# A change to a kernel

A Trainium2 kernel in Tile for eight cores. Each change is traced through the code before it is run; then its result is given, and at the end why.

## The inputs

From the reference program:

~~~python
kernel_name = 'mk_sandwich_d2_jaxref_r8_40702d'
~~~

The reference program's inputs, by name, type and shape, before any split over the cores:

~~~text
L0_attn_hidden_states: bfloat16 [2, 512, 256]
L0_attn_Wq: bfloat16 [256, 2048]
L0_attn_Wk: bfloat16 [256, 2048]
L0_attn_Wv: bfloat16 [256, 2048]
L0_attn_Wo: bfloat16 [2048, 256]
L0_attn_bo: bfloat16 [256]
L0_ffn_router_w: bfloat16 [256, 8]
L0_ffn_gate_w: bfloat16 [8, 256, 256]
L0_ffn_up_w: bfloat16 [8, 256, 256]
L0_ffn_down_w: bfloat16 [8, 256, 256]
L0_ffn_shared_gate_w: bfloat16 [256, 256]
L0_ffn_shared_up_w: bfloat16 [256, 256]
L0_ffn_shared_down_w: bfloat16 [256, 256]
L1_attn_Wqkv: bfloat16 [256, 384]
L1_attn_bqkv: bfloat16 [384]
L1_attn_Wo: bfloat16 [256, 256]
L1_attn_bo: bfloat16 [256]
L1_ffn_router_w: bfloat16 [256, 8]
L1_ffn_gate_w: bfloat16 [8, 256, 256]
L1_ffn_up_w: bfloat16 [8, 256, 256]
L1_ffn_down_w: bfloat16 [8, 256, 256]
L1_ffn_shared_gate_w: bfloat16 [256, 256]
L1_ffn_shared_up_w: bfloat16 [256, 256]
L1_ffn_shared_down_w: bfloat16 [256, 256]
~~~

## The kernel

This version passes the check below.

~~~python
from concourse import mybir
import concourse.bass as bass
from contextlib import ExitStack
F32 = mybir.dt.float32
BF = mybir.dt.bfloat16
FH = mybir.dt.float16
ALU = mybir.AluOpType
ACT = mybir.ActivationFunctionType
ET = mybir.EngineType
G = [list(range(8))]
EPS = 1e-5
KVS = 1.0 / 16.0
def input_shard_spec():
    hs = ("core_b", "hbm")
    return {
        "L0_attn_hidden_states": ("core_a", None, None),
        "L0_attn_Wk": (None, hs),
        "L0_attn_Wv": (None, hs),
    }
def kernel(tc, ins, outs):
    with tc.manual_schedule(engines={ET.PE, ET.Activation, ET.DVE, ET.Pool}):
        body(tc, ins, outs)
def body(tc, ins, outs):
    nc = tc.nc
    V, S, T, P, SY = nc.vector, nc.scalar, nc.tensor, nc.gpsimd, nc.sync
    with ExitStack() as ctx:
        cst = ctx.enter_context(tc.sbuf_pool(name="cst", bufs=1))
        hp_ = ctx.enter_context(tc.sbuf_pool(name="hp", bufs=3))
        def ct(name, shape, dt=FH):
            return cst.tile(shape, dt, name=name)
        pool = {}
        def pt_(name="pa"):
            return pool["p"].tile([128, 512], F32, name=name, tag="r", bufs=pool["n"])
        def keep(name):
            return pool["p"].tile([128, 512], F32, name=name, tag="k" + name, bufs=1)
        x = ins["L0_attn_hidden_states"]
        xb = ct("xb", [128, 4, 256], BF)
        xr = x[0].rearrange("(t p) d -> p t d", p=128)
        SY.dma_start(out=xb[:, 0:2], in_=xr[:, 0:2])
        wkv = ct("wkv", [128, 2, 1024], BF)
        S.dma_start(out=xb[:, 2:4], in_=xr[:, 2:4])
        SY.dma_start(out=wkv[:, :, 0:512], in_=ins["L0_attn_Wk"].rearrange("(k p) n -> p k n", p=128))
        S.dma_start(out=wkv[:, :, 512:1024], in_=ins["L0_attn_Wv"].rearrange("(k p) n -> p k n", p=128))
        wq = ct("wq", [128, 2, 2048], BF)
        SY.dma_start(out=wq[:], in_=ins["L0_attn_Wq"].rearrange("(k p) n -> p k n", p=128))
        wo = ct("wo", [128, 16, 256], BF)
        rwb = ct("rwb", [128, 4, 8], BF)
        for i, L in enumerate(("L0", "L1")):
            SY.dma_start(out=rwb[:, 2 * i:2 * i + 2], in_=ins[L + "_ffn_router_w"].rearrange("(k p) n -> p k n", p=128))
        wqkv = ct("wqkv", [128, 2, 384], BF)
        SY.dma_start(out=wqkv[:], in_=ins["L1_attn_Wqkv"].rearrange("(k p) n -> p k n", p=128))
        SY.dma_start(out=wo[:], in_=ins["L0_attn_Wo"].rearrange("(k p) n -> p k n", p=128))
        brow = ct("brow", [128, 896], BF)
        def load_ffn(L):
            w = {}
            gu = ct(L + "gu", [128, 9, 2, 2, 256], BF)
            dn = ct(L + "dn", [128, 9, 2, 256], BF)
            SY.dma_start(out=gu[:, 8, 0], in_=ins[L + "_ffn_shared_gate_w"].rearrange("(k p) n -> p k n", p=128))
            SY.dma_start(out=gu[:, 8, 1], in_=ins[L + "_ffn_shared_up_w"].rearrange("(k p) n -> p k n", p=128))
            SY.dma_start(out=dn[:, 8], in_=ins[L + "_ffn_shared_down_w"].rearrange("(k p) n -> p k n", p=128))
            for e in range(8):
                for q, nm in ((0, "gate"), (1, "up")):
                    SY.dma_start(out=gu[:, e, q], in_=ins[L + "_ffn_%s_w" % nm][e].rearrange("(k p) n -> p k n", p=128))
                SY.dma_start(out=dn[:, e], in_=ins[L + "_ffn_down_w"][e].rearrange("(k p) n -> p k n", p=128))
            w["gu"], w["dn"] = gu, dn
            return w
        zer = ct("zer", [128, 512], BF)
        V.memset(zer[:], 0.0)
        identf = ct("identf", [128, 128], F32)
        P.memset(identf[:], 0.0)
        P.affine_select(out=identf[:], in_=identf[:], compare_op=ALU.not_equal, fill=1.0, base=0,
                        pattern=[[-1, 128]], channel_multiplier=1)
        junk = ct("junk", [128, 8], F32)
        S.activation(out=junk[:], in_=zer[:, 0:8], func=ACT.Silu)
        mhalf = ct("mhalf", [128, 8], F32)
        V.memset(mhalf[:], -0.5)
        phalf = ct("phalf", [128, 1], F32)
        V.memset(phalf[:], 0.5)
        blk4 = ct("blk4", [128, 4], BF)
        V.memset(blk4[:], 0.0)
        for j in range(4):
            V.memset(blk4[32 * j:32 * j + 32, j:j + 1], 1.0)
        one1 = ct("one1", [128, 1], BF)
        V.memset(one1[:], 1.0)
        stt = ct("stt", [128, 13, 3, 6], F32)
        V.memset(stt[:, :, 1, :], 0.0)
        V.memset(stt[:, :, 1, 2:3], 256 * EPS)
        va = ct("va", [128, 4, 4, 2, 65])
        V.memset(va[:, :, :, :, 64:65], 1.0)
        pid_v = V.partition_id()
        ident = ct("ident", [128, 128])
        nident = ct("nident", [128, 128])
        V.tensor_scalar(out=nident[:], in0=identf[:], scalar1=-1.0, scalar2=None, op0=ALU.mult)
        V.tensor_copy(ident[:], identf[:])
        hident = ct("hident", [128, 128])
        identb = ct("identb", [128, 128], BF)
        P.tensor_copy(identb[:], identf[:])
        P.memset(brow[:], 0.0)
        iota8 = ct("iota8", [128, 8], F32)
        P.iota(iota8[:], pattern=[[1, 8]], base=0, channel_multiplier=0, allow_small_or_imprecise_dtypes=True)
        stA = ExitStack()
        pool["p"] = stA.enter_context(tc.psum_pool(name="psA", bufs=1))
        pool["n"] = 5
        pool["w"] = "w"
        def warm(n, dep=None, cols=512):
            w = pool["p"].tile([128, 512], F32, name="warm", tag=pool["w"], bufs={"r": pool["n"], "w": 1, "gu0": 3}[pool["w"]])
            for i in range(n):
                T.matmul(out=w[0:128 if dep is None else dep.shape[1], 0:cols], lhsT=zer[:, 0:128] if dep is None else dep,
                         rhs=zer[:, 0:cols], start=True, stop=True)
        warm(8)
        si = [0]
        def ln_stats(src, nm, pw=True):
            i = si[0]
            si[0] += 1
            V.bn_stats(out=stt[:, i, 0, :], in_=src)
            mv = ct(nm + "mv", [128, 2], F32)
            V.bn_aggr(out=mv[:], in_=stt[:, i, 0:2])
            rs = ct(nm + "rs", [128, 1], F32)
            P.tensor_tensor(out=rs[:], in0=mv[:, 1:2], in1=mhalf[:, 0:1], op=ALU.pow)
            return mv, rs
        def transp(dst, src_tiles, eng, nm, dt=FH, idn=None):
            pt = pt_("pt" + nm)
            pv = pt[:].bitcast(dt) if dt != F32 else pt[:]
            n = len(src_tiles)
            for i, s_ in enumerate(src_tiles):
                T.transpose(out=pv[:, i * 128:(i + 1) * 128], in_=s_, identity=(idn or ident)[:])
            if eng is S:
                S.copy(out=dst, in_=pv[:, 0:n * 128])
            else:
                V.tensor_copy(dst, pv[:, 0:n * 128])
        own = pid_v % 4
        b4 = (pid_v // 4) * 4
        mvA = ct("mvA", [128, 4, 2], F32)
        rsA = ct("rsA", [128, 4], F32)
        xn = ct("xn", [128, 4, 256])
        xT = ct("xT", [128, 4, 2, 128])
        def bn(t):
            V.bn_stats(out=stt[:, t, 0, :], in_=xb[:, t])
        def agg(t):
            V.bn_aggr(out=mvA[:, t], in_=stt[:, t, 0:2])
            if t == 0:
                V.tensor_scalar(out=xn[:, t], in0=xb[:, t], scalar1=mvA[:, t, 0:1], scalar2=None, op0=ALU.subtract)
            else:
                S.activation(out=xn[:, t], in_=xb[:, t], func=ACT.Identity, scale=-1.0, bias=mvA[:, t, 0:1])
            if t % 2:
                P.tensor_tensor(out=rsA[:, t - 1:t + 1], in0=mvA[:, t - 1:t + 1, 1], in1=mhalf[:, 0:2], op=ALU.pow)
        si[0] = 4
        bn(0)
        agg(0)
        bn(1)
        bn(2)
        agg(1)
        bn(3)
        agg(2)
        agg(3)
        ka = ct("ka", [128, 4, 512])
        pkk = [keep("pkk0"), keep("pkk1")]
        pool["n"] = 5
        def trA(t):
            pt = pt_("ptA")
            for k in range(2):
                T.matmul(out=pt[:, k * 128:k * 128 + 128], lhsT=xn[:, t, k * 128:k * 128 + 128], rhs=(nident if t else ident)[:], start=True, stop=True)
            dst = xT[:, t].rearrange("p k n -> p (k n)")
            if t in (1, 2):
                V.tensor_copy(dst, pt[:, 0:256])
            else:
                S.copy(out=dst, in_=pt[:, 0:256])
        def kvproj(t):
            pk = pt_("pk")
            pvs = [pt_("pv")] if t < 3 else [pt_("pv"), pt_("pv")]
            n = 512 // len(pvs)
            for dk in range(2):
                T.matmul(out=pk[:], lhsT=xT[:, t, dk], rhs=wkv[:, dk, 0:512], start=dk == 0, stop=dk == 1)
            for i, p in enumerate(pvs):
                for dk in range(2):
                    T.matmul(out=p[:, 0:n], lhsT=xT[:, t, dk], rhs=wkv[:, dk, 512 + i * n:512 + (i + 1) * n], start=dk == 0, stop=dk == 1)
            S.activation(out=ka[:, t], in_=pk[:], func=ACT.Relu, scale=rsA[:, t:t + 1])
            for i, p in enumerate(pvs):
                dst = va[:, t, i * n // 128:(i + 1) * n // 128, :, 0:64]
                src = p[:, 0:n].rearrange("p (h a w) -> p h a w", a=2, w=64)
                if i:
                    S.activation(out=dst, in_=src, func=ACT.Copy, scale=rsA[:, t:t + 1])
                else:
                    V.tensor_scalar(out=dst, in0=src, scalar1=rsA[:, t:t + 1], scalar2=None, op0=ALU.mult)
        def kvmm(t):
            for h in range(4):
                T.matmul(out=pkk[h // 2][:, (h % 2) * 130:(h % 2) * 130 + 130], lhsT=ka[:, t, h * 128:(h + 1) * 128],
                         rhs=va[:, t, h].rearrange("p a w -> p (a w)"),
                         start=(t == 0 and h % 2 == 0), stop=t == 3, skip_group_check=True)
        SY.dma_start(out=brow[0:1, 0:256], in_=ins["L0_attn_bo"].rearrange("(o n) -> o n", o=1))
        SY.dma_start(out=brow[0:1, 256:640], in_=ins["L1_attn_bqkv"].rearrange("(o n) -> o n", o=1))
        SY.dma_start(out=brow[0:1, 640:896], in_=ins["L1_attn_bo"].rearrange("(o n) -> o n", o=1))
        e0 = ct("e0", [128, 128], BF)
        P.memset(e0[:], 0.0)
        P.memset(e0[0:1], 1.0)
        onesm = ct("onesm", [128, 128], F32)
        P.memset(onesm[:], 1.0 / 256)
        wqp = ct("wqp", [128, 2, 2, 4, 128], BF)
        wkp = ct("wkp", [128, 2, 2, 128], BF)
        bqp = ct("bqp", [128, 2, 4, 128], BF)
        bkp = ct("bkp", [128, 2, 128], BF)
        for t_ in (wqp, wkp, bqp, bkp):
            P.memset(t_[:], 0.0)
        sel = ct("sel", [64, 32, 64], BF)
        for k in range(2):
            sl = slice(32 * k, 32 * k + 32)
            P.tensor_copy(sel[sl], identf[sl, sl].unsqueeze(2).to_broadcast([32, 32, 64]))
        rwf = {}
        rw0 = {}
        mvo = ct("mvo", [128, 2], F32)
        V.tensor_copy(mvo[:], mvA[:, bass.ds(own, 1)].rearrange("p s n -> p (s n)"))
        nx0 = ct("nx0", [128, 256], F32)
        V.tensor_scalar(out=nx0[:], in0=xb[:, bass.ds(own, 1)].rearrange("p s n -> p (s n)"), scalar1=mvo[:, 0:1], scalar2=-1.0,
                        op0=ALU.subtract, op1=ALU.mult)
        clipA = ct("clipA", [128, 1], F32)
        P.tensor_tensor(out=clipA[:], in0=mvo[:, 1:2], in1=phalf[:], op=ALU.pow)
        P.tensor_scalar(out=clipA[:], in0=clipA[:], scalar1=1e-6 * KVS, scalar2=None, op0=ALU.mult)
        vx0 = ct("vx0", [128, 1], F32)
        P.tensor_scalar(out=vx0[:], in0=mvo[:, 1:2], scalar1=1.0, scalar2=None, op0=ALU.add)
        trA(0)
        trA(1)
        kvproj(0)
        trA(2)
        kvproj(1)
        trA(3)
        kvmm(0)
        kvproj(2)
        kvmm(1)
        kvproj(3)
        kvmm(2)
        xTo = ct("xTo", [128, 256])
        V.tensor_copy(xTo[:], xT[:, bass.ds(own, 1)].rearrange("p s k n -> p (s k n)"))
        kvmm(3)
        pay = ct("pay", [128, 4, 65])
        kvall = ct("kvall", [128, 8, 260])
        for b in range(2):
            for hh in range(2):
                src = pkk[b][64 * hh:64 * hh + 64, 0:260].rearrange("p (h w) -> p h w", w=130)[:, :, 65 * hh:65 * hh + 65]
                dst = pay[64 * hh:64 * hh + 64, 2 * b:2 * b + 2]
                if b == 0:
                    V.tensor_scalar(out=dst, in0=src, scalar1=KVS, scalar2=None, op0=ALU.mult)
                else:
                    S.mul(out=dst, in_=src, mul=KVS)
        with tc.collective(replica_groups=G, shared_outs=[kvall[:]], sems=1) as cc:
            inc = cc.remote_dma_broadcast_einops(kvall[:], pay[:].rearrange("p h w -> p (h w)"),
                                                 remote_sem=cc.sems[0], repeat="R p f -> S p R f")
            cc.wait_inc(cc.sems[0], inc, acquire=[kvall[:]])
        nxT = {}
        def transpose_nx(nx, nm, pt, eng):
            nxT[nm] = ct(nm + "nxT", [128, 2, 128], F32)
            for k in range(2):
                T.transpose(out=pt[:, k * 128:k * 128 + 128], in_=nx[:, k * 128:k * 128 + 128], identity=identf[:])
            f = nxT[nm][:].rearrange("p k n -> p (k n)")
            if eng is S:
                S.copy(out=f, in_=pt[:, 0:256])
            else:
                V.tensor_copy(f, pt[:, 0:256])
        def logits(xt, L, pl):
            for dk in range(2):
                T.matmul(out=pl[:, 0:8], lhsT=xt[:, dk], rhs=rwf[L][:, dk], start=dk == 0, stop=dk == 1)
        qT = ct("qT", [128, 16, 128])
        for i, L in enumerate(("L0", "L1")):
            rw0[L] = ct(L + "rw0", [128, 2, 8], F32)
            V.tensor_scalar(out=rw0[L][:], in0=rwb[:, 2 * i:2 * i + 2], scalar1=0.5, scalar2=None, op0=ALU.mult)
        lx = {"L0": ct("lx0", [128, 8], F32), "L1": ct("lx1", [128, 8], F32)}
        for i in range(4):
            if i == 1:
                transpose_nx(nx0, "L0", pt_("ptx"), S)
                pr = pt_("pr")
                for li, L in enumerate(("L0", "L1")):
                    for dk in range(2):
                        T.matmul(out=pr[:, 8 * li:8 * li + 8], lhsT=onesm[:], rhs=rw0[L][:, dk], start=dk == 0, stop=dk == 1)
                for li, L in enumerate(("L0", "L1")):
                    rwf[L] = ct(L + "rwf", [128, 2, 8], F32)
                    V.tensor_tensor(out=rwf[L][:], in0=rw0[L][:], in1=pr[:, 8 * li:8 * li + 8].unsqueeze(1).to_broadcast([128, 2, 8]),
                                    op=ALU.subtract)
            if i == 3:
                plx = pt_("plx")
                logits(nxT["L0"], "L0", plx)
            pq = pt_("pq")
            for k in range(4):
                c = i * 4 + k
                for dk in range(2):
                    T.matmul(out=pq[:, k * 128:(k + 1) * 128], lhsT=wq[:, dk, c * 128:(c + 1) * 128],
                             rhs=xTo[:, dk * 128:dk * 128 + 128], start=dk == 0, stop=dk == 1)
            dst = qT[:, 4 * i:4 * i + 4].rearrange("p a b -> p (a b)")
            if i % 2:
                V.tensor_scalar(out=dst, in0=pq[:], scalar1=0.0, scalar2=None, op0=ALU.max)
            else:
                S.activation(out=dst, in_=pq[:], func=ACT.Relu)
        kvs = ct("kvs", [128, 16, 65])
        V.tensor_copy(kvs[:].rearrange("p h w -> p (h w)"), kvall[:, bass.ds(b4, 4)].rearrange("p s f -> p (s f)"))
        V.tensor_scalar(out=hident[:], in0=identf[:], scalar1=0.5, scalar2=None, op0=ALU.mult)
        V.tensor_copy(lx["L0"][:], plx[:, 0:8])
        for dk in range(2):
            for v in range(2):
                P.tensor_copy(wqp[:, dk, v].rearrange("p r (j d) -> p r j d", d=32)[:, :, :, 0:8],
                              wqkv[:, dk, 0:256].rearrange("p (j v r d) -> p v r j d", v=2, r=4, d=8)[:, v])
                P.tensor_copy(wkp[:, dk, v].rearrange("p (j d) -> p j d", d=32)[:, :, 0:8],
                              wqkv[:, dk, 256:320].rearrange("p (j v d) -> p v j d", v=2, d=8)[:, v])
        for v in range(2):
            P.tensor_copy(bqp[0:1, v].rearrange("p r (j d) -> p r j d", d=32)[:, :, :, 0:8],
                          brow[0:1, 256:512].rearrange("p (j v r d) -> p v r j d", v=2, r=4, d=8)[:, v])
            P.tensor_copy(bkp[0:1, v].rearrange("p (j d) -> p j d", d=32)[:, :, 0:8],
                          brow[0:1, 512:576].rearrange("p (j v d) -> p v j d", v=2, d=8)[:, v])
        W0 = load_ffn("L0")
        wo1 = ct("wo1", [128, 2, 256], BF)
        SY.dma_start(out=wo1[:], in_=ins["L1_attn_Wo"].rearrange("(k p) n -> p k n", p=128))
        W1 = load_ffn("L1")
        pn = [keep("pkk0"), keep("pkk1")]
        for c in range(16):
            for hh in range(2):
                sl = slice(64 * hh, 64 * hh + 64)
                T.matmul(out=pn[hh][:, c:c + 1], lhsT=qT[sl, c], rhs=kvs[sl, c, 64:65], start=True, stop=True)
        num = [pt_("num") for b in range(4)]
        for c in range(16):
            for hh in range(2):
                sl = slice(64 * hh, 64 * hh + 64)
                T.matmul(out=num[c // 4][sl, (c % 4) * 128:(c % 4) * 128 + 128], lhsT=kvs[sl, c, 0:64], rhs=qT[sl, c], start=True, stop=True)
        nrm = ct("nrm", [128, 16, 2], F32)
        nrb = ct("nrb", [128, 2, 32], BF)
        for hh in range(2):
            V.tensor_scalar(out=nrm[:, :, hh], in0=pn[hh][:, 0:16], scalar1=clipA[:], scalar2=None, op0=ALU.max)
        V.reciprocal(nrm[:], nrm[:])
        nrf = nrm[:].rearrange("p c h -> p (c h)")
        V.tensor_copy(nrb[:, 0], nrf)
        V.tensor_tensor(out=nrb[:, 1], in0=nrf, in1=nrb[:, 0], op=ALU.subtract)
        pnT = pt_("pnT")
        pnv = pnT[:].bitcast(BF)
        T.transpose(out=pnv[0:64, 0:128], in_=nrb[:].rearrange("p a h -> p (a h)"), identity=identb[:])
        nT = ct("nT", [64, 128], BF)
        V.tensor_copy(nT[:], pnv[0:64, 0:128])
        oT = ct("oT", [128, 16, 128])
        rBs = ct("rBs", [128, 4, 512], F32)
        for b in range(4):
            rB = keep("pkk%d" % (b - 1)) if b in (1, 2) else pt_("rB")
            for i in range(4):
                T.matmul(out=rB[:, i * 128:i * 128 + 128], lhsT=sel[:, 8 * b + 2 * i:8 * b + 2 * i + 2].rearrange("k h d -> k (h d)"),
                         rhs=nT[:], start=True, stop=True)
            S.copy(out=rBs[:, b], in_=rB[:])
            V.tensor_tensor(out=oT[:, 4 * b:4 * b + 4].rearrange("p c t -> p (c t)"), in0=num[b][:], in1=rBs[:, b], op=ALU.mult)
        pw = [keep("pkk0"), keep("pkk1")]
        for f in range(2):
            T.matmul(out=pw[f][:, 0:128], lhsT=e0[:], rhs=brow[:, f * 128:f * 128 + 128], start=True, stop=False)
        for c in range(16):
            for f in range(2):
                T.matmul(out=pw[f][:, 0:128], lhsT=oT[:, c], rhs=wo[:, c, f * 128:f * 128 + 128], start=False, stop=c == 15)
        bq8 = ct("bq8", [128, 2, 4], F32)
        bk2 = ct("bk2", [128, 2], F32)
        bv = ct("bv", [128, 64], F32)
        def gut(q):
            return pool["p"].tile([128, 512], F32, name="gu%d" % q, tag="gu%d" % q, bufs=3 - q)
        def bias_mm():
            pbq = gut(0)
            for v in range(2):
                for r in range(4):
                    T.matmul(out=pbq[:, v * 4 + r:v * 4 + r + 1], lhsT=bqp[:, v, r], rhs=e0[:, 0:1], start=True, stop=True)
                T.matmul(out=pbq[:, 8 + v:9 + v], lhsT=bkp[:, v], rhs=e0[:, 0:1], start=True, stop=True)
            T.matmul(out=pbq[:, 16:80], lhsT=e0[:], rhs=brow[:, 576:640], start=True, stop=True)
            return pbq
        def bias_copy(pbq):
            V.tensor_copy(bq8[:].rearrange("p v r -> p (v r)"), pbq[:, 0:8])
            V.tensor_copy(bk2[:], pbq[:, 8:10])
            V.tensor_copy(bv[:], pbq[:, 16:80])
        def residual(pws, nx, vx, nm, L=None, al=None, fill=(0, 0)):
            i = si[0]
            si[0] += 1
            mv = ct(nm + "mv", [128, 2], F32)
            rs = ct(nm + "rs", [128, 1], F32)
            cp = ct(nm + "cp", [128, 256], F32)
            q = ct(nm + "q", [128, 1], F32)
            u = ct(nm + "u", [128, 1], F32)
            scr = ct(nm + "scr", [128, 256], F32)
            c2 = ct(nm + "c2", [128, 1], F32)
            npw = ct(nm + "npw", [128, 256], F32)
            if L:
                for h in range(2):
                    V.bn_stats(out=stt[:, i, 2 * h, :], in_=pws[h])
                    S.copy(out=cp[:, 128 - 128 * h:256 - 128 * h], in_=pws[1 - h])
                V.bn_aggr(out=mv[:], in_=stt[:, i])
                src = cp[:]
            else:
                V.bn_stats(out=stt[:, i, 0, :], in_=pws[0])
                V.bn_aggr(out=mv[:], in_=stt[:, i, 0:2])
                src = pws[0]
            P.tensor_tensor(out=rs[:], in0=mv[:, 1:2], in1=mhalf[:, 0:1], op=ALU.pow)
            V.reciprocal(q[:], mv[:, 1:2])
            V.scalar_tensor_tensor(out=scr[:], in0=src, scalar=-2.0 / 256, in1=nx[:], op0=ALU.mult, op1=ALU.mult, accum_out=c2[:])
            V.scalar_tensor_tensor(out=u[:], in0=q[:], scalar=-EPS, in1=vx[:], op0=ALU.mult, op1=ALU.add)
            S.activation(out=npw[:], in_=src, func=ACT.Identity, scale=-1.0, bias=mv[:, 0:1])
            if L:
                warm(fill[0])
                pt = al[0]("ptl")
                pT = ct(nm + "pT", [128, 2, 128], F32)
                for k in (1, 0):
                    T.transpose(out=pt[:, k * 128:k * 128 + 128], in_=cp[:, k * 128:k * 128 + 128], identity=identf[:])
                S.copy(out=pT[:].rearrange("p k n -> p (k n)"), in_=pt[:, 0:256])
                warm(fill[1])
                pl = al[1]("pll")
                logits(pT, L, pl)
            v2 = ct(nm + "v2", [128, 1], F32)
            V.scalar_tensor_tensor(out=v2[:], in0=rs[:], scalar=c2[:], in1=u[:], op0=ALU.mult, op1=ALU.add)
            rs2 = ct(nm + "rs2", [128, 1], F32)
            P.tensor_tensor(out=rs2[:], in0=v2[:], in1=mhalf[:, 0:1], op=ALU.pow)
            xh = ct(nm + "xh", [128, 256])
            V.scalar_tensor_tensor(out=xh[:], in0=npw[:], scalar=rs[:], in1=nx[:], op0=ALU.mult, op1=ALU.add)
            l8 = None
            if L:
                l8 = ct(nm + "l8", [128, 8], F32)
                V.scalar_tensor_tensor(out=l8[:], in0=pl[:, 0:8], scalar=rs[:], in1=lx[L][:], op0=ALU.mult, op1=ALU.subtract)
            vn = ct(nm + "vn", [128, 1], F32)
            P.tensor_scalar(out=vn[:], in0=v2[:], scalar1=1.0, scalar2=None, op0=ALU.add)
            nxn = ct(nm + "nx", [128, 256], F32)
            P.tensor_scalar(out=nxn[:], in0=npw[:], scalar1=rs[:], scalar2=None, op0=ALU.mult)
            P.tensor_tensor(out=nxn[:], in0=nxn[:], in1=nx[:], op=ALU.add)
            return xh, nxn, rs2, vn, l8
        def moe(res, W, L, last=False, a="", py=None):
            xh, _, rs2, _, l8 = res
            py = keep("py") if py is None else py
            m8 = ct(a + L + "m8", [128, 8], F32)
            V.max(out=m8[:], in_=l8[:])
            if L == "L0":
                pbq = bias_mm()
            th = ct(a + L + "th", [128, 1], F32)
            S.activation(out=th[:], in_=m8[:, 0:1], func=ACT.Tanh, scale=rs2[:])
            dr = ct(a + L + "dr", [128, 128])
            V.tensor_scalar(out=dr[:], in0=nident[:], scalar1=rs2[:], scalar2=None, op0=ALU.mult)
            ix = ct(a + L + "ix", [128, 8], mybir.dt.uint32)
            V.max_index(out=ix[:], in_max=m8[:], in_values=l8[:])
            ixf = ct(a + L + "ixf", [128, 1], F32)
            V.tensor_copy(ixf[:], ix[:, 0:1])
            pxb = gut(1)
            for dk in range(2):
                T.matmul(out=pxb[:, dk * 128:dk * 128 + 128], lhsT=xh[:, dk * 128:dk * 128 + 128], rhs=dr[:], start=True, stop=True)
            xTb = ct(a + L + "xTb", [128, 2, 128])
            S.copy(out=xTb[:].rearrange("p k n -> p (k n)"), in_=pxb[:, 0:256])
            dsc = ct(a + L + "dsc", [128, 128])
            V.scalar_tensor_tensor(out=dsc[:], in0=dr[:], scalar=th[:], in1=dr[:], op0=ALU.mult, op1=ALU.add)
            mask = ct(a + L + "mask", [128, 8])
            V.tensor_scalar(out=mask[:], in0=iota8[:], scalar1=ixf[:], scalar2=None, op0=ALU.is_equal)
            pxs = gut(1)
            for dk in range(2):
                T.matmul(out=pxs[:, dk * 128:dk * 128 + 128], lhsT=xh[:, dk * 128:dk * 128 + 128], rhs=dsc[:], start=True, stop=True)
            xsT = ct(a + L + "xsT", [128, 2, 128])
            V.tensor_copy(xsT[:].rearrange("p k n -> p (k n)"), pxs[:, 0:256])
            M = ct(a + L + "M", [128, 8, 128])
            first = [True]
            pg = {}
            def gu(e, q):
                xt = xTb if e == 8 else xsT
                pg[e, q] = gut(q)
                for f in range(2):
                    for dk in range(2):
                        T.matmul(out=pg[e, q][:, f * 128:f * 128 + 128],
                                 lhsT=W["gu"][:, e, q, dk, f * 128:f * 128 + 128],
                                 rhs=xt[:, dk], start=dk == 0, stop=dk == 1)
            def silu(e):
                sg = hp_.tile([128, 2, 128], FH, name="sg", tag="sg")
                S.activation(out=sg[:].rearrange("p f t -> p (f t)"), in_=pg[e, 0][:, 0:256], func=ACT.Silu, scale=1.0 if e == 8 else 0.5)
                return sg
            def msk(e, sg):
                sm = hp_.tile([128, 2, 128], FH, name="sm", tag="sm")
                V.tensor_tensor(out=sm[:], in0=sg[:], in1=M[:, e].unsqueeze(1).to_broadcast([128, 2, 128]), op=ALU.mult)
                return sm
            def hid(e, sm):
                h = hp_.tile([128, 2, 128], FH, name="h", tag="h")
                if e == 7:
                    for f in range(2):
                        V.tensor_tensor(out=h[:, f], in0=pg[e, 1][:, f * 128:f * 128 + 128], in1=sm[:, f], op=ALU.mult)
                else:
                    V.tensor_tensor(out=h[:].rearrange("p f t -> p (f t)"), in0=pg[e, 1][:, 0:256],
                                    in1=sm[:].rearrange("p f t -> p (f t)"), op=ALU.mult)
                return h
            def down(e, hm):
                for f in range(2):
                    T.matmul(out=py[:, 0:256], lhsT=hm[:, f], rhs=W["dn"][:, e, f], start=first[0], stop=(e == 7 and f == 1))
                    first[0] = False
            def masks(i):
                pm = pt_("pm")
                for e in range(4):
                    T.matmul(out=pm[:, e * 128:e * 128 + 128], lhsT=mask[:, i * 4 + e:i * 4 + e + 1].to_broadcast([128, 128]),
                             rhs=hident[:], start=True, stop=True)
                return pm
            def mcopy(i, pm):
                S.copy(out=M[:, i * 4:i * 4 + 4].rearrange("p e t -> p (e t)"), in_=pm[:])
            pm0 = masks(0)
            mcopy(0, pm0)
            gu(8, 0)
            gu(8, 1)
            if L == "L0":
                bias_copy(pbq)
            gu(0, 0)
            gu(0, 1)
            sg8 = silu(8)
            pm1 = masks(1)
            hm8 = hid(8, sg8)
            sg = silu(0)
            gu(1, 0)
            gu(1, 1)
            sm = {0: msk(0, sg)}
            down(8, hm8)
            gu(2, 0)
            sg = silu(1)
            mcopy(1, pm1)
            hm = hid(0, sm[0])
            sm[1] = msk(1, sg)
            sg = silu(2)
            for e in range(8):
                if e < 6:
                    gu(e + 2, 1)
                if e < 5:
                    gu(e + 3, 0)
                hn = hid(e + 1, sm[e + 1]) if e < 7 else None
                if e < 6:
                    sm[e + 2] = msk(e + 2, sg)
                if e < 5:
                    sg = silu(e + 3)
                down(e, hm)
                hm = hn
            if not last:
                S.activation(out=junk[:], in_=sg[:, 0, 0:8], func=ACT.Exp)
                warm(8)
            return py[:, 0:256]
        r0 = residual([p[:, 0:128] for p in pw], nx0, vx0, "r0", "L0", (pt_, pt_), (2, 2))
        warm(1)
        stA.close()
        stM = ExitStack()
        pool["p"] = stM.enter_context(tc.psum_pool(name="psM", bufs=1))
        pool["n"] = 2
        pool["w"] = "r"
        pyo = moe(r0, W0, "L0")
        r1 = residual([pyo], r0[1], r0[3], "r1")
        stM.close()
        stC = ExitStack()
        psV = ctx.enter_context(tc.psum_pool(name="psV", bufs=1))
        psC = stC.enter_context(tc.psum_pool(name="psC", bufs=1))
        pool["w"] = "w"
        pool["p"] = psC
        def psc2(name):
            return psC.tile([128, 1024], F32, name=name, tag="psc", bufs=3)
        drc = ct("drc", [128, 128])
        V.tensor_scalar(out=drc[:], in0=nident[:], scalar1=r1[2][:], scalar2=None, op0=ALU.mult)
        xcT = ct("xcT", [128, 2, 128])
        pxc = psc2("pxc")
        for dk in range(2):
            T.matmul(out=pxc[:, dk * 512:dk * 512 + 128], lhsT=r1[0][:, dk * 128:dk * 128 + 128], rhs=drc[:], start=True, stop=True)
        V.tensor_copy(xcT[:, 0], pxc[:, 0:128])
        S.copy(out=xcT[:, 1], in_=pxc[:, 512:640])
        kvp = ct("kvp", [128, 320])
        qc = ct("qc", [128, 2, 4, 128])
        def qproj(v, tiles):
            for r2 in range(2):
                for r in range(2):
                    for dk in range(2):
                        T.matmul(out=tiles[r2][:, r * 128:r * 128 + 128], lhsT=wqp[:, dk, v, 2 * r2 + r], rhs=xcT[:, dk],
                                 start=dk == 0, stop=dk == 1)
                V.tensor_tensor(out=qc[:, v, 2 * r2:2 * r2 + 2], in0=tiles[r2].rearrange("p (r t) -> p r t", r=2),
                                in1=bq8[:, v, 2 * r2:2 * r2 + 2].unsqueeze(2).to_broadcast([128, 2, 128]), op=ALU.add)
        pk2 = psc2("pk2")
        pk3 = psc2("pk3")
        def qtiles():
            return [p.tile([128, 512], F32, name="qt" + t, tag=t, bufs=1)[:, 0:256] for p, t in ((psV, "av"), (psC, "w"))]
        qproj(0, qtiles())
        for v in range(2):
            for dk in range(2):
                T.matmul(out=(pk3 if v else pk2)[:, 0:128], lhsT=wkp[:, dk, v], rhs=xcT[:, dk], start=dk == 0, stop=dk == 1)
            S.activation(out=kvp[:, v * 128:v * 128 + 128], in_=(pk3 if v else pk2)[:, 0:128], func=ACT.Identity, bias=bk2[:, v:v + 1])
        for dk in range(2):
            T.matmul(out=pk2[:, 512:576], lhsT=xcT[:, dk], rhs=wqkv[:, dk, 320:384], start=dk == 0, stop=dk == 1)
        V.tensor_tensor(out=kvp[:, 256:320], in0=pk2[:, 512:576], in1=bv[:], op=ALU.add)
        kva = ct("kva", [128, 8, 320])
        with tc.collective(replica_groups=G, shared_outs=[kva[:]], sems=1) as cc:
            inc = cc.remote_dma_broadcast_einops(kva[:], kvp[:], remote_sem=cc.sems[0], repeat="R p f -> S p R f")
            cc.wait_inc(cc.sems[0], inc, acquire=[kva[:]])
        v9 = ct("v9", [128, 4, 8, 9])
        kc = ct("kc", [128, 4, 2, 128])
        SCL = 1.0 / (8.0 ** 0.5)
        units = [(kt, v, jp) for kt in range(4) for v in range(2) for jp in range(2)]
        def scores(u):
            kt, v, jp = units[u]
            psc = psC.tile([128, 1024], F32, name="psc", tag="psc", bufs=3)
            for i in range(2):
                j = jp * 2 + i
                kk = kvp[32 * j:32 * j + 8, v * 128:v * 128 + 128] if kt == 0 else kc[32 * j:32 * j + 8, kt, v]
                T.matmul(out=psc[:, i * 512:i * 512 + 512], lhsT=kk,
                         rhs=qc[32 * j:32 * j + 8, v].rearrange("p r t -> p (r t)"), start=True, stop=True)
            return psc
        def av_mm(unit, pe, first=False):
            kt, v, jp = unit
            for i in range(2):
                g = (jp * 2 + i) * 2 + v
                for r in range(4):
                    h = 4 * g + r
                    T.matmul(out=av[:, h * 9:h * 9 + 9], lhsT=pe[:, i, r * 128:r * 128 + 128], rhs=v9[:, kt, g],
                             start=first and i == 0 and r == 0, stop=kt == 3, skip_group_check=True)
        fl = ct("fl", [1, 1], mybir.dt.int32)
        AX = mybir.AxisListType
        mq = ct("mq", [128, 2], F32)
        mk = ct("mk", [128, 2, 2], F32)
        pr8 = ct("pr8", [128, 2, 4], BF)
        def guard(step):
            if step == 0:
                V.tensor_reduce(out=mq[:], in_=qc[:].rearrange("p v r t -> p v (r t)"), axis=AX.X, op=ALU.max, apply_absolute_value=True)
                V.tensor_reduce(out=mk[:, 0], in_=kvp[:, 0:256].rearrange("p (v t) -> p v t", v=2), axis=AX.X, op=ALU.max, apply_absolute_value=True)
                V.tensor_reduce(out=mk[:, 1], in_=kc[:, 1:4].rearrange("p k v t -> p v k t"), axis=AX.XY, op=ALU.max, apply_absolute_value=True)
                V.tensor_tensor(out=mk[:, 0], in0=mk[:, 0], in1=mk[:, 1], op=ALU.max)
                V.tensor_tensor(out=mq[:], in0=mq[:], in1=mk[:, 0], op=ALU.mult)
                V.tensor_tensor(out=pr8[:], in0=mq[:].unsqueeze(2).to_broadcast([128, 2, 4]), in1=blk4[:].unsqueeze(1).to_broadcast([128, 2, 4]), op=ALU.mult)
            else:
                pf = psC.tile([128, 512], F32, name="pf", tag="w", bufs=1)
                T.matmul(out=pf[0:1, 0:8], lhsT=one1[:], rhs=pr8[:].rearrange("p v j -> p (v j)"), start=True, stop=True)
                pmx = ct("pmx", [1, 1], F32)
                V.tensor_reduce(out=pmx[:], in_=pf[0:1, 0:8], axis=AX.X, op=ALU.max)
                V.tensor_scalar(out=fl[:], in0=pmx[:], scalar1=60.0 * 8.0 ** 0.5, scalar2=None, op0=ALU.is_gt)
        def shifted():
            m32 = ct("m32", [128, 32], F32)
            def kk(kt, j, v):
                return kvp[32 * j:32 * j + 8, v * 128:v * 128 + 128] if kt == 0 else kc[32 * j:32 * j + 8, kt, v]
            for h in range(32):
                g, r = h // 4, h % 4
                j, v = g // 2, g % 2
                psm = pt_("psm")
                for kt in range(4):
                    T.matmul(out=psm[:, kt * 128:kt * 128 + 128], lhsT=qc[32 * j:32 * j + 8, v, r], rhs=kk(kt, j, v),
                             start=True, stop=True)
                V.tensor_reduce(out=m32[:, h:h + 1], in_=psm[:, 0:512], axis=mybir.AxisListType.X, op=ALU.max)
            mh = ct("mh", [128, 32], BF)
            ml = ct("ml", [128, 32], F32)
            V.tensor_copy(mh[:], m32[:])
            V.tensor_tensor(out=ml[:], in0=m32[:], in1=mh[:], op=ALU.subtract)
            mhf = ct("mhf", [128, 32], F32)
            V.tensor_copy(mhf[:], mh[:])
            nones = ct("nones", [128, 128], BF)
            V.memset(nones[:], -1.0)
            dg = ct("dg", [128, 2, 8, 128], BF)
            for v in range(2):
                for jp in range(2):
                    for i in range(2):
                        for r in range(4):
                            h = 4 * ((jp * 2 + i) * 2 + v) + r
                            for p, src in enumerate((mhf, ml)):
                                V.tensor_scalar(out=dg[:, p, i * 4 + r], in0=identf[:], scalar1=src[:, h:h + 1], scalar2=None, op0=ALU.mult)
                    for kt in range(4):
                        pe = hp_.tile([128, 2, 512], BF, name="pe", tag="pe")
                        for i in range(2):
                            j = jp * 2 + i
                            o = pt_("psh")[:]
                            T.matmul(out=o, lhsT=kk(kt, j, v), rhs=qc[32 * j:32 * j + 8, v].rearrange("p r t -> p (r t)"),
                                     start=True, stop=False)
                            for p in range(2):
                                T.matmul(out=o, lhsT=nones[:], rhs=dg[:, p, i * 4:i * 4 + 4].rearrange("p r t -> p (r t)"),
                                         start=False, stop=p == 1)
                            S.activation(out=pe[:, i], in_=o, func=ACT.Exp, scale=SCL)
                        av_mm((kt, v, jp), pe, first=(v == 0 and jp == 0 and kt == 0))
            S.activation(out=junk[:], in_=zer[:, 0:8], func=ACT.Silu)
        pend = [scores(0), scores(1)]
        qproj(1, qtiles())
        transpose_nx(r1[1], "L1", psV.tile([128, 512], F32, name="ptx1", tag="av", bufs=1), V)
        V.memset(v9[:, :, :, 8:9], 1.0)
        pend.append(scores(2))
        plx1 = psC.tile([128, 512], F32, name="plx1", tag="w", bufs=1)
        logits(nxT["L1"], "L1", plx1)
        V.tensor_copy(v9[:, 0, :, 0:8], kvp[:, 256:320].rearrange("p (g d) -> p g d", d=8))
        for i in range(1, 4):
            sl = bass.ds(b4 + (own + i) % 4, 1)
            V.tensor_copy(kc[:, i].rearrange("p v t -> p (v t)"), kva[:, sl, 0:256].rearrange("p s f -> p (s f)"))
            if i == 2:
                V.tensor_copy(lx["L1"][:], plx1[:, 0:8])
            V.tensor_copy(v9[:, i, :, 0:8], kva[:, sl, 256:320].rearrange("p s (g d) -> p (s g) d", d=8))
        av = psV.tile([128, 512], F32, name="av", tag="av", bufs=1)
        for u in range(16):
            psc = pend.pop(0)
            pe = hp_.tile([128, 2, 512], BF, name="pe", tag="pe")
            S.activation(out=pe[:].rearrange("p a b -> p (a b)"), in_=psc[:], func=ACT.Exp, scale=SCL)
            if u + 3 < 16:
                pend.append(scores(u + 3))
            if u in (5, 12):
                guard(u // 12)
            if u == 13:
                idx = {ET.DVE: V.value_load(fl[:], min_val=0, max_val=1), ET.Pool: P.value_load(fl[:], min_val=0, max_val=1),
                       ET.PE: T.value_load(fl[:], min_val=0, max_val=1), ET.Activation: S.value_load(fl[:], min_val=0, max_val=1)}
            av_mm(units[u], pe, first=u == 0)
        S.activation(out=junk[:], in_=pe[:, 0, 0:8], func=ACT.Silu)
        warm(1)
        stC.close()
        stD = ctx.enter_context(ExitStack())
        pool["p"] = stD.enter_context(tc.psum_pool(name="psD", bufs=1))
        pool["w"] = "gu0"
        fin = ct("fin", [128, 256], BF)
        def rest(a):
            rd = ct(a + "rd", [128, 32], F32)
            a3 = av[:, 0:288].rearrange("p (h w) -> p h w", w=9)
            V.reciprocal(rd[:], a3[:, :, 8])
            ocTs = []
            pw2 = [pt_("pw2"), pt_("pw2")]
            for f in range(2):
                T.matmul(out=pw2[f][:, 0:128], lhsT=e0[:], rhs=brow[:, 640 + f * 128:768 + f * 128], start=True, stop=False)
            for k in range(2):
                hs = slice(16 * k, 16 * k + 16)
                oc = ct(a + "oc%d" % k, [128, 16, 8])
                V.tensor_tensor(out=oc[:], in0=a3[:, hs, 0:8], in1=rd[:, hs].unsqueeze(2).to_broadcast([128, 16, 8]), op=ALU.mult)
                ocT = ct(a + "ocT%d" % k, [128, 128])
                pt = gut(0)
                pv = pt[:].bitcast(FH)
                T.transpose(out=pv[:, 0:128], in_=oc[:].rearrange("p h d -> p (h d)"), identity=ident[:])
                if k:
                    V.tensor_copy(ocT[:], pv[:, 0:128])
                else:
                    S.copy(out=ocT[:], in_=pv[:, 0:128])
                ocTs.append(ocT)
            for k in range(2):
                for f in range(2):
                    T.matmul(out=pw2[f][:, 0:128], lhsT=ocTs[k][:], rhs=wo1[:, k, f * 128:f * 128 + 128], start=False, stop=k == 1)
            r2 = residual([p[:, 0:128] for p in pw2], r1[1], r1[3], a + "r2", "L1", (lambda n: gut(0), lambda n: gut(1)), (2, 2))
            x3 = ct(a + "x3", [128, 256], F32)
            P.tensor_scalar(out=x3[:], in0=r2[1][:], scalar1=-1.0, scalar2=mvo[:, 0:1], op0=ALU.mult, op1=ALU.add)
            warm(2)
            pyo = moe(r2, W1, "L1", last=True, a=a, py=av)
            S.activation(out=junk[:], in_=zer[:, 0:8], func=ACT.Sqrt)
            V.bn_stats(out=stt[:, si[0], 0, :], in_=pyo)
            mv = ct(a + "finmv", [128, 2], F32)
            V.bn_aggr(out=mv[:], in_=stt[:, si[0], 0:2])
            rs = ct(a + "finrs", [128, 1], F32)
            sd = ct(a + "finsd", [128, 1], F32)
            S.activation(out=sd[:], in_=mv[:, 1:2], func=ACT.Sqrt)
            y = ct(a + "finy", [128, 256], F32)
            V.tensor_scalar(out=y[:], in0=pyo, scalar1=mv[:, 0:1], scalar2=None, op0=ALU.subtract)
            V.reciprocal(rs[:], sd[:])
            V.scalar_tensor_tensor(out=fin[:], in0=y[:], scalar=rs[:], in1=x3[:], op0=ALU.mult, op1=ALU.add)
        s0 = si[0]
        for arm in tc.Switch(idx, 2):
            si[0] = s0
            if arm:
                shifted()
            rest("ab"[arm])
        fall = ct("fall", [128, 8, 256], BF)
        ov = outs[0][:].rearrange("b (t p) d -> p (b t) d", p=128)
        with tc.collective(replica_groups=G, shared_outs=[fall[:]], sems=4) as cc:
            for i in range(4):
                sl = slice(32 * i, 32 * i + 32)
                inc = cc.remote_dma_broadcast_einops(fall[sl], fin[sl], remote_sem=cc.sems[i], repeat="R p f -> S p R f")
            for i, q in enumerate((SY, SY, SY, SY)):
                sl = slice(32 * i, 32 * i + 32)
                cc.wait_inc(cc.sems[i], inc, acquire=[fall[sl]])
                q.dma_start(out=ov[sl], in_=fall[sl])
~~~

## The check

Each version is built for the chip and then run in the instruction-level simulator with its race detector on. The run must end, and the outputs must be finite and agree with the reference within bounds. A version can fail by a data race, a semaphore race, a deadlock, NaN or inf, wrong values, a read of memory that it has not written, or a refusal by the build. The simulator fills memory that was never written with NaN and refuses most reads of bytes that still belong to an earlier tile. Tile gives a tile its slot at its first write; tiles of one tag take their slots in the order in which the code first writes them, while other ready work may be reordered; a deadlock over slots is found when the kernel is built.

## Change 1, to the kernel above

~~~diff
--- before.py
+++ after.py
@@ -199,12 +199,6 @@
         wkp = ct("wkp", [128, 2, 2, 128], BF)
         bqp = ct("bqp", [128, 2, 4, 128], BF)
         bkp = ct("bkp", [128, 2, 128], BF)
-        for t_ in (wqp, wkp, bqp, bkp):
-            P.memset(t_[:], 0.0)
-        sel = ct("sel", [64, 32, 64], BF)
-        for k in range(2):
-            sl = slice(32 * k, 32 * k + 32)
-            P.tensor_copy(sel[sl], identf[sl, sl].unsqueeze(2).to_broadcast([32, 32, 64]))
         rwf = {}
         rw0 = {}
         mvo = ct("mvo", [128, 2], F32)
@@ -217,6 +211,10 @@
         P.tensor_scalar(out=clipA[:], in0=clipA[:], scalar1=1e-6 * KVS, scalar2=None, op0=ALU.mult)
         vx0 = ct("vx0", [128, 1], F32)
         P.tensor_scalar(out=vx0[:], in0=mvo[:, 1:2], scalar1=1.0, scalar2=None, op0=ALU.add)
+        sel = ct("sel", [64, 32, 64], BF)
+        for k in range(2):
+            sl = slice(32 * k, 32 * k + 32)
+            P.tensor_copy(sel[sl], identf[sl, sl].unsqueeze(2).to_broadcast([32, 32, 64]))
         trA(0)
         trA(1)
         kvproj(0)
@@ -264,19 +262,6 @@
             V.tensor_scalar(out=rw0[L][:], in0=rwb[:, 2 * i:2 * i + 2], scalar1=0.5, scalar2=None, op0=ALU.mult)
         lx = {"L0": ct("lx0", [128, 8], F32), "L1": ct("lx1", [128, 8], F32)}
         for i in range(4):
-            if i == 1:
-                transpose_nx(nx0, "L0", pt_("ptx"), S)
-                pr = pt_("pr")
-                for li, L in enumerate(("L0", "L1")):
-                    for dk in range(2):
-                        T.matmul(out=pr[:, 8 * li:8 * li + 8], lhsT=onesm[:], rhs=rw0[L][:, dk], start=dk == 0, stop=dk == 1)
-                for li, L in enumerate(("L0", "L1")):
-                    rwf[L] = ct(L + "rwf", [128, 2, 8], F32)
-                    V.tensor_tensor(out=rwf[L][:], in0=rw0[L][:], in1=pr[:, 8 * li:8 * li + 8].unsqueeze(1).to_broadcast([128, 2, 8]),
-                                    op=ALU.subtract)
-            if i == 3:
-                plx = pt_("plx")
-                logits(nxT["L0"], "L0", plx)
             pq = pt_("pq")
             for k in range(4):
                 c = i * 4 + k
@@ -291,7 +276,8 @@
         kvs = ct("kvs", [128, 16, 65])
         V.tensor_copy(kvs[:].rearrange("p h w -> p (h w)"), kvall[:, bass.ds(b4, 4)].rearrange("p s f -> p (s f)"))
         V.tensor_scalar(out=hident[:], in0=identf[:], scalar1=0.5, scalar2=None, op0=ALU.mult)
-        V.tensor_copy(lx["L0"][:], plx[:, 0:8])
+        for t_ in (wqp, wkp, bqp, bkp):
+            P.memset(t_[:], 0.0)
         for dk in range(2):
             for v in range(2):
                 P.tensor_copy(wqp[:, dk, v].rearrange("p r (j d) -> p r j d", d=32)[:, :, :, 0:8],
@@ -307,11 +293,12 @@
         wo1 = ct("wo1", [128, 2, 256], BF)
         SY.dma_start(out=wo1[:], in_=ins["L1_attn_Wo"].rearrange("(k p) n -> p k n", p=128))
         W1 = load_ffn("L1")
-        pn = [keep("pkk0"), keep("pkk1")]
+        warm(4)
+        pn = keep("pkk0")
         for c in range(16):
             for hh in range(2):
                 sl = slice(64 * hh, 64 * hh + 64)
-                T.matmul(out=pn[hh][:, c:c + 1], lhsT=qT[sl, c], rhs=kvs[sl, c, 64:65], start=True, stop=True)
+                T.matmul(out=pn[:, 2 * c + hh:2 * c + hh + 1], lhsT=qT[sl, c], rhs=kvs[sl, c, 64:65], start=True, stop=True)
         num = [pt_("num") for b in range(4)]
         for c in range(16):
             for hh in range(2):
@@ -319,17 +306,28 @@
                 T.matmul(out=num[c // 4][sl, (c % 4) * 128:(c % 4) * 128 + 128], lhsT=kvs[sl, c, 0:64], rhs=qT[sl, c], start=True, stop=True)
         nrm = ct("nrm", [128, 16, 2], F32)
         nrb = ct("nrb", [128, 2, 32], BF)
-        for hh in range(2):
-            V.tensor_scalar(out=nrm[:, :, hh], in0=pn[hh][:, 0:16], scalar1=clipA[:], scalar2=None, op0=ALU.max)
-        V.reciprocal(nrm[:], nrm[:])
         nrf = nrm[:].rearrange("p c h -> p (c h)")
+        V.tensor_scalar(out=nrf, in0=pn[:, 0:32], scalar1=clipA[:], scalar2=None, op0=ALU.max)
+        V.reciprocal(nrf, nrf)
         V.tensor_copy(nrb[:, 0], nrf)
         V.tensor_tensor(out=nrb[:, 1], in0=nrf, in1=nrb[:, 0], op=ALU.subtract)
+        def wt(name):
+            return pool["p"].tile([128, 512], F32, name=name, tag="w", bufs=1)
+        transpose_nx(nx0, "L0", wt("ptx"), S)
+        warm(2)
+        pr = wt("pr")
+        for li, L in enumerate(("L0", "L1")):
+            for dk in range(2):
+                T.matmul(out=pr[:, 8 * li:8 * li + 8], lhsT=onesm[:], rhs=rw0[L][:, dk], start=dk == 0, stop=dk == 1)
         pnT = pt_("pnT")
         pnv = pnT[:].bitcast(BF)
         T.transpose(out=pnv[0:64, 0:128], in_=nrb[:].rearrange("p a h -> p (a h)"), identity=identb[:])
         nT = ct("nT", [64, 128], BF)
         V.tensor_copy(nT[:], pnv[0:64, 0:128])
+        for li, L in enumerate(("L0", "L1")):
+            rwf[L] = ct(L + "rwf", [128, 2, 8], F32)
+            V.tensor_tensor(out=rwf[L][:], in0=rw0[L][:], in1=pr[:, 8 * li:8 * li + 8].unsqueeze(1).to_broadcast([128, 2, 8]),
+                            op=ALU.subtract)
         oT = ct("oT", [128, 16, 128])
         rBs = ct("rBs", [128, 4, 512], F32)
         for b in range(4):
@@ -337,8 +335,12 @@
             for i in range(4):
                 T.matmul(out=rB[:, i * 128:i * 128 + 128], lhsT=sel[:, 8 * b + 2 * i:8 * b + 2 * i + 2].rearrange("k h d -> k (h d)"),
                          rhs=nT[:], start=True, stop=True)
+            if b == 2:
+                plx = wt("plx")
+                logits(nxT["L0"], "L0", plx)
             S.copy(out=rBs[:, b], in_=rB[:])
             V.tensor_tensor(out=oT[:, 4 * b:4 * b + 4].rearrange("p c t -> p (c t)"), in0=num[b][:], in1=rBs[:, b], op=ALU.mult)
+        V.tensor_copy(lx["L0"][:], plx[:, 0:8])
         pw = [keep("pkk0"), keep("pkk1")]
         for f in range(2):
             T.matmul(out=pw[f][:, 0:128], lhsT=e0[:], rhs=brow[:, f * 128:f * 128 + 128], start=True, stop=False)
@@ -411,6 +413,8 @@
             vn = ct(nm + "vn", [128, 1], F32)
             P.tensor_scalar(out=vn[:], in0=v2[:], scalar1=1.0, scalar2=None, op0=ALU.add)
             nxn = ct(nm + "nx", [128, 256], F32)
+            if not L:
+                return xh, nxn, rs2, vn, lambda: V.scalar_tensor_tensor(out=nxn[:], in0=npw[:], scalar=rs[:], in1=nx[:], op0=ALU.mult, op1=ALU.add)
             P.tensor_scalar(out=nxn[:], in0=npw[:], scalar1=rs[:], scalar2=None, op0=ALU.mult)
             P.tensor_tensor(out=nxn[:], in0=nxn[:], in1=nx[:], op=ALU.add)
             return xh, nxn, rs2, vn, l8
@@ -540,6 +544,7 @@
             return psC.tile([128, 1024], F32, name=name, tag="psc", bufs=3)
         drc = ct("drc", [128, 128])
         V.tensor_scalar(out=drc[:], in0=nident[:], scalar1=r1[2][:], scalar2=None, op0=ALU.mult)
+        r1[4]()
         xcT = ct("xcT", [128, 2, 128])
         pxc = psc2("pxc")
         for dk in range(2):
@@ -568,6 +573,7 @@
         for dk in range(2):
             T.matmul(out=pk2[:, 512:576], lhsT=xcT[:, dk], rhs=wqkv[:, dk, 320:384], start=dk == 0, stop=dk == 1)
         V.tensor_tensor(out=kvp[:, 256:320], in0=pk2[:, 512:576], in1=bv[:], op=ALU.add)
+        transpose_nx(r1[1], "L1", psc2("ptx1"), V)
         kva = ct("kva", [128, 8, 320])
         with tc.collective(replica_groups=G, shared_outs=[kva[:]], sems=1) as cc:
             inc = cc.remote_dma_broadcast_einops(kva[:], kvp[:], remote_sem=cc.sems[0], repeat="R p f -> S p R f")
@@ -655,17 +661,12 @@
             S.activation(out=junk[:], in_=zer[:, 0:8], func=ACT.Silu)
         pend = [scores(0), scores(1)]
         qproj(1, qtiles())
-        transpose_nx(r1[1], "L1", psV.tile([128, 512], F32, name="ptx1", tag="av", bufs=1), V)
         V.memset(v9[:, :, :, 8:9], 1.0)
         pend.append(scores(2))
-        plx1 = psC.tile([128, 512], F32, name="plx1", tag="w", bufs=1)
-        logits(nxT["L1"], "L1", plx1)
         V.tensor_copy(v9[:, 0, :, 0:8], kvp[:, 256:320].rearrange("p (g d) -> p g d", d=8))
         for i in range(1, 4):
             sl = bass.ds(b4 + (own + i) % 4, 1)
             V.tensor_copy(kc[:, i].rearrange("p v t -> p (v t)"), kva[:, sl, 0:256].rearrange("p s f -> p (s f)"))
-            if i == 2:
-                V.tensor_copy(lx["L1"][:], plx1[:, 0:8])
             V.tensor_copy(v9[:, i, :, 0:8], kva[:, sl, 256:320].rearrange("p s (g d) -> p (s g) d", d=8))
         av = psV.tile([128, 512], F32, name="av", tag="av", bufs=1)
         for u in range(16):
@@ -674,6 +675,10 @@
             S.activation(out=pe[:].rearrange("p a b -> p (a b)"), in_=psc[:], func=ACT.Exp, scale=SCL)
             if u + 3 < 16:
                 pend.append(scores(u + 3))
+            if u == 0:
+                plx1 = psC.tile([128, 512], F32, name="plx1", tag="w", bufs=1)
+                logits(nxT["L1"], "L1", plx1)
+                V.tensor_copy(lx["L1"][:], plx1[:, 0:8])
             if u in (5, 12):
                 guard(u // 12)
             if u == 13:
~~~

### Trace

1. The hunks in order:
- Memsets of `wqp, wkp, bqp, bkp` and the `sel` build leave their place; `sel` (Pool, SBUF) returns after `vx0`.
- The `i == 1` and `i == 3` blocks leave the q loop (`ptx`, `pr`, `plx`, tag `r`).
- The `lx["L0"]` copy leaves; the four Pool memsets enter before the bias and weight scatters.
- `warm(4)` enters (tag `w`); `pn` becomes one bank, `pkk0`, with columns `2c+hh`, instead of two.
- `nrm` is filled by one op from `pn[:, 0:32]`; `wt` (tag `w`, 1 slot) takes `ptx`, `pr`, `plx`; `rwf` comes after `nT`.
- `plx` is written at `b == 2`; its copy comes after the loop.
- `residual` without `L` returns a lambda that writes `nxn`; `r1[4]()` follows `drc`.
- `ptx1` moves to tag `psc` before the K/V collective; `plx1` (tag `w`) moves to `u == 0`.

2. Pool moves. Do the scatters still land on zeros? `P.memset(t_[:], 0.0)` now stands directly before `P.tensor_copy(wqp[:, dk, v]...`. Both are Pool instructions on tracked tiles, so Tile derives the write-after-write dependency. Readers such as `lhsT=wqp[:, dk, v, 2 * r2 + r]` and `lhsT=bqp[:, v, r]` come much later. `sel` is written from `identf` and first read by the `rB` matmuls, also later. This closes.

3. Indexing of `nrm`. The old layout was `nrm[:, c, hh]`, flattened to 2c+hh. The new matmuls write column 2c+hh: c=0 gives 0 and 1, c=7 gives 14 and 15, c=15 gives 30 and 31. `pn[:, 0:32]` is therefore fully written and in `nrf` order. The V operands are one PSUM tensor and one pointer scalar, which is legal. The values have the right places if the matmuls land cleanly.

4. Tag `w` in `psA`. The pool has `r` 5, `kpkk0`, `kpkk1` and `w`, 8 banks in all. After `warm(8)`, first writes on `w` run `warm(4)`, `ptx`, `warm(2)`, `pr`, `plx`, then the warms of `residual` and `warm(1)`. Each release is traced:
- `ptx` is freed by `S.copy(out=f...)`, which waits on nothing later.
- `pr` is freed by the two `rwf` ops on V, placed after the `nT` copy and before any `oT` multiply.
- `plx` needs `rwf`, already issued on V, and is freed by `V.tensor_copy(lx["L0"][:], plx[:, 0:8])`.

On V that copy follows the four `oT` multiplies; they need S copies of `rB`, which need only the PE matmuls. At `b == 2` PE puts `logits` after `rB`'s matmuls. No engine waits on an instruction behind itself.

5. Tag `r` in that stretch: `num` takes four slots and `pnT` the fifth. `rB` at b=0 waits for `pnT`, freed by the `nT` copy. At b=1 and b=2 the banks are `pkk0` and `pkk1`. `pkk0` is freed by the `nrm` max; `pkk1` last held `kvmm` data, read into `pay`. At b=3 `rB` waits for a slot freed by the b=0 copy or multiply. No cycle appears.

6. Who touches `pn`'s bank at once? The lines:
`sl = slice(64 * hh, 64 * hh + 64)`
`T.matmul(out=pn[:, 2 * c + hh:2 * c + hh + 1], lhsT=qT[sl, c], rhs=kvs[sl, c, 64:65], start=True, stop=True)`
For hh=0 the operands start at SBUF partition 0 with K=64; for hh=1 they start at 64, K=64. The row position follows the operand start partition, so these are different row tiles, (0, 0) and (64, 0). The output has M=128 columns of `qT`, so each matmul writes partitions 0 to 127, all four quadrants.

7. Trips. c=0, hh=0: row tile 0 writes column 0 of `pkk0`. c=0, hh=1: row tile 64 writes column 1 of the same bank and quadrants. c=7: columns 14 and 15, alternating again. c=15: columns 30 and 31. All 32 matmuls alternate between two row tiles in one bank. In the version before, `pn[hh]` put hh=0 in `pkk0` and hh=1 in `pkk1`, so a bank saw one row tile only.

8. Does anything order neighbours? Both are TensorE instructions with no data dependency: the columns and sources are disjoint. The Trainium skill (TensorE page) states that matmuls on different row groups overlap in the array, starting a few ns apart. The Trainium skill (PSUM page) states that different row tiles may not access one bank at the same time, that software must synchronise them, and that two such writes into one bank and quadrant collide, with silently wrong sums at one or two columns. Width here is exactly one column. Tile gives same-bank TensorE pairs queue order only, which is not enough across row tiles, and no manual wait stands between them. The question stays open as a real fault.

9. Is `num` a similar case, to test the distinction? It writes `num[c // 4][sl, ...]` with source `kvs[sl, c, 0:64]`: row tile 0 to output partitions 0-63, row tile 64 to 64-127. Quadrants are disjoint, which the same PSUM page reports clean. `scores` uses `i * 512` to put its two row tiles in separate banks. `pn` alone has shared quadrants.

10. Deferred `nxn`. `r1[4]()` issues a V op from `npw`, `rs`, `nx`, all SBUF and written inside `residual`. It runs before `transpose_nx(r1[1], ...)` and before `rest` reads `r1[1]`. `moe` never receives `r1`, so the lambda in position 4 is not mistaken for logits. Closed by the call order.

11. `psc` slots: `pxc`, `pk2`, `pk3`, then `ptx1` in the slot freed by the two `xcT` copies. `scores(0)` to `scores(2)` follow as `pk2`, `pk3`, `ptx1` release through V and S ops already issued. `plx1` on `w` follows `qproj(1)`'s tile and precedes `pf` at u=12; its copy on V is issued at u=0. `nxT["L1"]` and `rwf["L1"]` are written earlier, and `lx["L1"]` is read only in `rest`.

12. Weighing: slots, order and first writes hold everywhere else. The standing fault is the pair of row tiles in `pn`'s single bank, present from the first pair c=0 and repeated through c=15, reached before the later phases. The forecast is a PSUM bank conflict between unordered TensorE writes, reported as a race; wrong sums would be the secondary symptom.

Verdict before the run: it fails with a data race (chance of passing: 8 in 100).

### Result

The version failed with a data race.

~~~text
concourse.bass_interp.WorkerRaceCondition: Worker process crashed during simulation: 1 (exit code 1), 2 (exit code 1), 3 (exit code 1), 4 (exit code 1), 5 (exit code 1), 6 (exit code 1), 7 (exit code 1), 8 (exit code 1)
Worker 1 raised bass_rust.PsumBankConflict: PSUM bank conflict (core 0): PE WRITE(pkk0_425) and the earlier PE WRITE(pkk0_425) both use PSUM bank 1, partitions 0-31, and nothing orders them: the earlier instruction is PE instruction #174 and engine PE is only synchronized with PE instructions through #164. PSUM collision: two Tensor Engine matmuls from different row tiles (stationary operands at SBUF partitions 0 and 64, tiling mode 64x128) write the same PSUM bank quadrant (partitions 0-127 and 0-127) without ordering. The PE array runs different row tiles of one tiling mode concurrently; on  [cut]
Prior Instruction I-426 :  PE Matmult wait:S[DVE_88]>=39 out=[dt.float32@pkk0_425_set:[[512, 128], [1, 1]]] in=[dt.float16@kvs_341_set+64:[[1040, 64], [1, 1]], dt.float16@qT_294_set:[[2048, 64], [1, 128]]] start_tensor_calc=True stop_tensor_calc=True tile_size=(64, 128) tile_position=(0, 0) ldweights=False  layer=timed_kernel
Current Instruction I-427 :  PE Matmult out=[dt.float32@pkk0_425_set+1:[[512, 128], [1, 1]]] in=[dt.float16@kvs_341_set+66624:[[1040, 64], [1, 1]], dt.float16@qT_294_set+131072:[[2048, 64], [1, 128]]] start_tensor_calc=True stop_tensor_calc=True tile_size=(64, 128) tile_position=(64, 0) ldweights=False  layer=timed_kernel
Prior Instruction Traceback:
File "kernel.py", line 22, in kernel
body(tc, ins, outs)
File "kernel.py", line 301, in body
T.matmul(out=pn[:, 2 * c + hh:2 * c + hh + 1], lhsT=qT[sl, c], rhs=kvs[sl, c, 64:65], start=True, stop=True)
~~~

## Trying a fix

Step 8 found it. I-426 and I-427, tile positions (0, 0) and (64, 0), are the hh=0 and hh=1 matmuls into `pkk0_425`, bank 1; PE is synchronized only through #164, before #174. Each half needs its own bank, so `pkk1` returns for hh=1.

~~~diff
--- before.py
+++ after.py
@@ -295,9 +295,9 @@
         W1 = load_ffn("L1")
         warm(4)
-        pn = keep("pkk0")
+        pn = [keep("pkk0"), keep("pkk1")]
         for c in range(16):
             for hh in range(2):
                 sl = slice(64 * hh, 64 * hh + 64)
-                T.matmul(out=pn[:, 2 * c + hh:2 * c + hh + 1], lhsT=qT[sl, c], rhs=kvs[sl, c, 64:65], start=True, stop=True)
+                T.matmul(out=pn[hh][:, c:c + 1], lhsT=qT[sl, c], rhs=kvs[sl, c, 64:65], start=True, stop=True)
         num = [pt_("num") for b in range(4)]
         for c in range(16):
@@ -308,5 +308,6 @@
         nrb = ct("nrb", [128, 2, 32], BF)
         nrf = nrm[:].rearrange("p c h -> p (c h)")
-        V.tensor_scalar(out=nrf, in0=pn[:, 0:32], scalar1=clipA[:], scalar2=None, op0=ALU.max)
+        for hh in range(2):
+            V.tensor_scalar(out=nrm[:, :, hh], in0=pn[hh][:, 0:16], scalar1=clipA[:], scalar2=None, op0=ALU.max)
         V.reciprocal(nrf, nrf)
         V.tensor_copy(nrb[:, 0], nrf)
~~~

Each bank of `pn` now sees one row tile, and the two max ops fill `nrm` in the order 2c+hh that `nrf` reads. The pool stays at 8 banks: five `r`, `pkk0`, `pkk1`, `w`. `rB` at b=2 waits for the second max, which is ahead of it on V. The remaining risk is a later fault in the moved `plx`, `ptx1` or deferred `nxn`, none of which shows a cycle or missing write. Chance of passing: 90 in 100.

The patched version passed the check.

The pass confirms that one bank per row tile removes the conflict, and that the moves kept from the change stand together; no run tested a single hunk alone, and the patched version was not run on a chip. The patch cures the fault. It gives up the single bank and the single max op for `pn`. "Each half needs its own bank" is too strong: an ordering wait between the row tiles would also serve. The `rB` matmuls run on PE, not on V; the second max stands on V ahead of the `nT` copy that they also need.

## Why change 1 failed

The rule that decides stands in the Trainium skill's PSUM page: different row tiles of one tiling mode may not write one bank quadrant unordered. Before the change `pn[hh]` gave each row tile its own bank, so the queue order that Tile leaves between TensorE writes was enough. A chip would be harmed: that page records silently wrong sums at one or two columns.

The trace in hindsight. The forecast was right, by the right cause. Steps 6 to 8 decided it: operand starts 0 and 64, all four quadrants, one bank, queue order only. Step 7's "All 32 matmuls" recounts as 16 times 2. Step 9's reading of `num` as disjoint quadrants fits the pass, since the patched version keeps those lines. The passes over tags `w`, `r` and `psc` and over the deferred `nxn` fit it too: the patch leaves `w`, `psc` and `nxn` alone, and brings `pkk1` back into use for `pn` beside `r`. One statement in step 9 is too strong: the clean result that the page reports for disjoint quadrants was measured between two different engines, while for row tiles the page measures a collision within one quadrant and quotes a rule for the whole bank.

To carry over. When matmuls whose operands start at different SBUF partitions are moved into one PSUM tile, check whether their outputs share a quadrant of that bank; disjoint columns and PE queue order do not separate row tiles of one tiling mode.
